# A change to a kernel

A Trainium2 kernel in Tile for eight cores. Each change is traced through the code before it is run; then its result is given, and at the end why.

## The inputs

From the reference program:

~~~python
kernel_name = 'mk_seq_preln_d1_jaxref_r4_3d0f44'
~~~

The reference program's inputs, by name, type and shape, before any split over the cores:

~~~text
L0_attn_hidden_states: bfloat16 [2, 2048, 1024]
L0_attn_wq: bfloat16 [1024, 1024]
L0_attn_bq: bfloat16 [1024]
L0_attn_wk: bfloat16 [1024, 1024]
L0_attn_bk: bfloat16 [1024]
L0_attn_wv: bfloat16 [1024, 1024]
L0_attn_bv: bfloat16 [1024]
L0_attn_wl: bfloat16 [1024, 1024]
L0_attn_bl: bfloat16 [1024]
L0_ffn_gate_w: bfloat16 [8, 1024]
L0_ffn_base_w: bfloat16 [1024, 1024]
L0_ffn_base_b: bfloat16 [1024]
L0_ffn_lora_A: bfloat16 [8, 16, 1024]
L0_ffn_lora_B: bfloat16 [8, 1024, 16]
~~~

## The kernel

This version passes the check below.

~~~python
from concourse import bass, mybir
from concourse.masks import make_identity
from concourse.kernels.custom_comms.mesh import tile_mesh_allgather_device
BF = mybir.dt.bfloat16
F32 = mybir.dt.float32
U32 = mybir.dt.uint32
ACT = mybir.ActivationFunctionType
ALU = mybir.AluOpType
AX = mybir.AxisListType
GROUPS = [list(range(8))]
ALL = ("core_a", "core_b", "hbm")
EPS = 1e-5
NT = 4
def input_shard_spec():
    return {
        "L0_attn_hidden_states": ("core_a", ("core_b", "hbm"), None),
        "L0_attn_wq": (ALL, None),
        "L0_attn_wk": (ALL, None),
        "L0_attn_wv": (ALL, None),
        "L0_ffn_base_w": (ALL, None),
    }
def kernel(tc, ins, outs):
    nc = tc.nc
    x_in = ins["L0_attn_hidden_states"]
    out = outs[0]
    x_flat = x_in[:, :, :].flatten().rearrange("(i p d) -> i p d", p=128, d=1024)
    out_v = out[:, :, :].flatten().rearrange("(r i p d) -> i p r d", r=8, i=NT, p=128, d=1024)
    from contextlib import ExitStack
    with ExitStack() as es:
        P = lambda name, bufs: es.enter_context(tc.sbuf_pool(name=name, bufs=bufs))
        cst = P("cst", 1)
        wk = P("wk", 2)
        stg = P("stg", 2)
        ps_mm = es.enter_context(tc.psum_pool(name="ps_mm", bufs=2))
        ps_t = es.enter_context(tc.psum_pool(name="ps_t", bufs=2))
        ps_s = es.enter_context(tc.psum_pool(name="ps_s", bufs=2))
        ident = cst.tile([128, 128], BF, name="ident")
        make_identity(nc, ident[:])
        xs = [cst.tile([128, 1024], BF, name=f"x{i}") for i in range(NT)]
        wsh = [wk.tile([128, 1024], BF, name="wsh") for n in range(4)]
        wnames = ["L0_attn_wq", "L0_attn_wk", "L0_attn_wv", "L0_ffn_base_w"]
        nc.sync.dma_start(out=wsh[0][:], in_=ins[wnames[0]][:, :])
        nc.scalar.dma_start(out=xs[0][:], in_=x_flat[0])
        nc.sync.dma_start(out=wsh[1][:], in_=ins[wnames[1]][:, :])
        nc.scalar.dma_start(out=xs[1][:], in_=x_flat[1])
        nc.sync.dma_start(out=wsh[2][:], in_=ins[wnames[2]][:, :])
        nc.sync.dma_start(out=wsh[3][:], in_=ins[wnames[3]][:, :])
        for i in range(2, NT):
            nc.sync.dma_start(out=xs[i][:], in_=x_flat[i])
        bias_bc = cst.tile([128, 3, 1024], BF, name="bias_bc")
        for n, bn in enumerate(("L0_attn_bq", "L0_attn_bk", "L0_attn_bv")):
            nc.sync.dma_start(
                out=bias_bc[:, n, :], in_=ins[bn][:].unsqueeze(0).broadcast_to([128, 1024])
            )
        bb_bc = cst.tile([128, 1024], BF, name="bb_bc")
        nc.sync.dma_start(
            out=bb_bc[:], in_=ins["L0_ffn_base_b"][:].unsqueeze(0).broadcast_to([128, 1024])
        )
        la_sb = cst.tile([128, 1024], BF, name="la_sb")
        nc.sync.dma_start(
            out=la_sb[:], in_=ins["L0_ffn_lora_A"][:, :, :].rearrange("e r d -> (e r) d")
        )
        gw_sb = cst.tile([8, 1024], BF, name="gw_sb")
        nc.sync.dma_start(out=gw_sb[:], in_=ins["L0_ffn_gate_w"][:, :])
        lb_sb = cst.tile([128, 8, 8, 16], BF, name="lb_sb")
        for ob in range(8):
            nc.sync.dma_start(
                out=lb_sb[:, ob, :, :],
                in_=ins["L0_ffn_lora_B"][:, ob * 128:(ob + 1) * 128, :].rearrange(
                    "e o r -> o e r"
                ),
            )
        iota8 = cst.tile([128, 8], F32, name="iota8")
        nc.gpsimd.iota(
            iota8[:], pattern=[[1, 8]], base=0, channel_multiplier=0,
            allow_small_or_imprecise_dtypes=True,
        )
        mhalf = cst.tile([128, 1], F32, name="mhalf")
        nc.gpsimd.memset(mhalf[:], -0.5)
        qbd = [cst.tile([128, 32, 4, 32], BF, name=f"qbd{b}") for b in range(2)]
        vbd = [cst.tile([128, 32, 4, 32], BF, name=f"vbd{b}") for b in range(2)]
        for b in range(2):
            nc.gpsimd.memset(qbd[b][:], 0.0)
            nc.gpsimd.memset(vbd[b][:], 0.0)
        wT = [cst.tile([128, 8, 8, 128], BF, name=f"wT{n}") for n in range(4)]
        for n in range(4):
            pt = ps_t.tile([128, 8, 128], BF, name="pt")
            for k in range(8):
                nc.tensor.transpose(pt[:, k, :], wsh[n][:, k * 128:(k + 1) * 128], ident[:])
            wst = wk.tile([128, 8, 128], BF, name="wst")
            nc.vector.tensor_copy(out=wst[:], in_=pt[:])
            tile_mesh_allgather_device(
                tc, wT[n][:].rearrange("p r k o -> p r (k o)"),
                wst[:].rearrange("p k o -> p (k o)"),
                "R p f -> S p R f", replica_groups=GROUPS, stream=f"w{n%2}",
            )
        rga = cst.tile([128, 8, 136], BF, name="rga")
        pt = ps_t.tile([128, 8, 128], BF, name="pt")
        for k in range(8):
            nc.tensor.transpose(pt[:, k, :], la_sb[:, k * 128:(k + 1) * 128], ident[:])
        nc.scalar.copy(out=rga[:, :, 0:128], in_=pt[:])
        pt = ps_t.tile([128, 8, 128], BF, name="pt")
        for k in range(8):
            nc.tensor.transpose(pt[:, k, 0:8], gw_sb[:, k * 128:(k + 1) * 128], ident[0:8, 0:8])
        nc.scalar.copy(out=rga[:, :, 128:136], in_=pt[:, :, 0:8])
        lB = cst.tile([128, 8, 128], BF, name="lB")
        pt = ps_t.tile([128, 8, 128], BF, name="pt")
        for ob in range(8):
            nc.tensor.transpose(
                pt[:, ob, :], lb_sb[:, ob, :, :].rearrange("p e r -> p (e r)"), ident[:]
            )
        nc.scalar.copy(out=lB[:], in_=pt[:])
        def layernorm(src, tag):
            st = wk.tile([128, 2, 6], F32, name=f"st{tag}")
            for c in range(2):
                nc.vector.bn_stats(out=st[:, c, :], in_=src[:, c * 512:(c + 1) * 512])
            mv = wk.tile([128, 2], F32, name=f"mv{tag}")
            nc.vector.bn_aggr(out=mv[:], in_=st[:].rearrange("p a b -> p (a b)"))
            ve = wk.tile([128, 1], F32, name=f"ve{tag}")
            nc.vector.tensor_scalar_add(ve[:], mv[:, 1:2], EPS)
            rs = wk.tile([128, 1], F32, name=f"rs{tag}")
            nc.gpsimd.tensor_tensor(out=rs[:], in0=ve[:], in1=mhalf[:], op=ALU.pow)
            xn = wk.tile([128, 1024], BF, name=f"xn{tag}")
            nc.vector.tensor_scalar(
                out=xn[:], in0=src, scalar1=mv[:, 0:1], scalar2=rs[:],
                op0=ALU.subtract, op1=ALU.mult,
            )
            pt = ps_t.tile([128, 8, 128], BF, name="pt")
            for k in range(8):
                nc.tensor.transpose(pt[:, k, :], xn[:, k * 128:(k + 1) * 128], ident[:])
            return pt
        xnT = [None] * NT
        state = [dict() for _ in range(NT)]
        def ln1(i):
            pt = layernorm(xs[i][:], "a")
            xnT[i] = cst.tile([128, 8, 128], BF, name=f"xnT{i}")
            nc.scalar.copy(out=xnT[i][:], in_=pt[:])
        def proj(i, n):
            raw = wk.tile([128, 1024], BF, name="raw")
            for b in range(2):
                pm = ps_mm.tile([128, 512], F32, name="pm")
                for k in range(8):
                    nc.tensor.matmul(
                        pm[:].rearrange("p (a b) -> p a b", a=4), xnT[i][:, k, :],
                        wT[n][:, 4 * b:4 * b + 4, k, :],
                        start=(k == 0), stop=(k == 7),
                    )
                nc.scalar.copy(out=raw[:, b * 512:(b + 1) * 512], in_=pm[:])
            qb = wk.tile([128, 1024], BF, name="qb")
            nc.gpsimd.tensor_tensor(out=qb[:], in0=raw[:], in1=bias_bc[:, n, :], op=ALU.add)
            tt = wk.tile([128, 32, 32], BF, name=f"tt{n}")
            if n < 2:
                nc.vector.transpose(
                    out=tt[:].rearrange("p s h -> p h s"), in_=qb[:].rearrange("p (h d) -> p h d", h=32)
                )
            else:
                nc.vector.transpose(
                    out=tt[:].rearrange("p s d -> p d s"), in_=qb[:].rearrange("p (t d) -> p d t", t=32)
                )
            state[i][n] = tt
            if n in (0, 2):
                bd = (qbd if n == 0 else vbd)[i % 2]
                for g in range(4):
                    nc.sync.dma_start(
                        out=bd[g * 32:(g + 1) * 32, :, g, :], in_=tt[g * 32:(g + 1) * 32, :, :]
                    )
        def attn(i):
            kt = state[i][1]
            sc = ps_s.tile([128, 32, 32], F32, name="sc")
            for s in range(32):
                nc.tensor.matmul(
                    sc[:, s, :], qbd[i % 2][:, s, :, :].rearrange("p g h -> p (g h)"), kt[:, s, :],
                    start=True, stop=True,
                )
            mx = wk.tile([128, 32], F32, name="mx")
            nc.vector.tensor_reduce(out=mx[:], in_=sc[:], axis=AX.X, op=ALU.max)
            sm = wk.tile([128, 32, 32], F32, name="sm")
            nc.vector.tensor_tensor(
                out=sm[:], in0=sc[:], in1=mx[:].unsqueeze(2).broadcast_to([128, 32, 32]), op=ALU.subtract
            )
            ex = wk.tile([128, 32, 32], BF, name="ex")
            nc.scalar.activation(out=ex[:], in_=sm[:], func=ACT.Exp, scale=float(1.0 / 32 ** 0.5))
            pT = wk.tile([128, 32, 32], BF, name="pT")
            nc.vector.transpose(out=pT[:], in_=ex[:])
            sums = wk.tile([128, 32], F32, name="sums")
            nc.vector.tensor_reduce(out=sums[:], in_=ex[:], axis=AX.X, op=ALU.add)
            rc = wk.tile([128, 32], F32, name="rc")
            nc.vector.reciprocal(rc[:], sums[:])
            rT = wk.tile([128, 32], F32, name="rT")
            nc.vector.transpose(out=rT[:], in_=rc[:])
            state[i]["pT"], state[i]["rT"] = pT, rT
        def ctx(i):
            pT, rT = state[i]["pT"], state[i]["rT"]
            cx = ps_s.tile([128, 32, 32], F32, name="sc")
            for s in range(32):
                nc.tensor.matmul(
                    cx[:, s, :], vbd[i % 2][:, s, :, :].rearrange("p g d -> p (g d)"), pT[:, s, :],
                    start=True, stop=True,
                )
            cs = wk.tile([128, 32, 32], F32, name="sm")
            nc.vector.transpose(out=cs[:], in_=cx[:].rearrange("p s h -> p h s"))
            y = wk.tile([128, 1024], F32, name="y", bufs=1)
            nc.vector.tensor_tensor(
                out=y[:].rearrange("p (h d) -> p h d", h=32), in0=cs[:],
                in1=rT[:].unsqueeze(2).broadcast_to([128, 32, 32]), op=ALU.mult,
            )
            nc.vector.tensor_tensor(out=y[:], in0=y[:], in1=xs[i][:], op=ALU.add)
            yb = wk.tile([128, 1024], F32, name="yb", bufs=1)
            nc.gpsimd.tensor_tensor(out=yb[:], in0=y[:], in1=bb_bc[:], op=ALU.add)
            state[i]["yb"] = yb
            pt = layernorm(y[:], "b")
            zT = wk.tile([128, 8, 128], BF, name="zT")
            nc.scalar.copy(out=zT[:], in_=pt[:])
            state[i]["zT"] = zT
        def ffn(i):
            zT, yb = state[i]["zT"], state[i]["yb"]
            pg = ps_mm.tile([128, 512], F32, name="pm")
            for k in range(8):
                nc.tensor.matmul(
                    pg[:, 0:136], zT[:, k, :], rga[:, k, :], start=(k == 0), stop=(k == 7)
                )
            lg = wk.tile([128, 8], F32, name="lg")
            nc.vector.tensor_copy(out=lg[:], in_=pg[:, 128:136])
            m8 = wk.tile([128, 8], F32, name="m8")
            nc.vector.max(out=m8[:], in_=lg[:])
            ix = wk.tile([128, 8], U32, name="ix")
            nc.vector.max_index(out=ix[:], in_max=m8[:], in_values=lg[:])
            ixf = wk.tile([128, 2], F32, name="ixf")
            nc.vector.tensor_copy(out=ixf[:], in_=ix[:, 0:2])
            dl = wk.tile([128, 1], F32, name="dl")
            nc.vector.tensor_tensor(out=dl[:], in0=m8[:, 1:2], in1=m8[:, 0:1], op=ALU.subtract)
            e2 = wk.tile([128, 1], F32, name="e2")
            nc.scalar.activation(out=e2[:], in_=dl[:], func=ACT.Exp)
            w12 = wk.tile([128, 2], F32, name="w12")
            nc.vector.tensor_scalar(
                out=dl[:], in0=e2[:], scalar1=0.5, scalar2=0.5, op0=ALU.mult, op1=ALU.add
            )
            nc.vector.reciprocal(w12[:, 0:1], dl[:])
            nc.vector.tensor_tensor(out=w12[:, 1:2], in0=w12[:, 0:1], in1=e2[:], op=ALU.mult)
            wf = wk.tile([128, 8], F32, name="wf")
            wf2 = wk.tile([128, 8], F32, name="wf2")
            nc.vector.tensor_scalar(
                out=wf[:], in0=iota8[:], scalar1=ixf[:, 0:1], scalar2=w12[:, 0:1],
                op0=ALU.is_equal, op1=ALU.mult,
            )
            nc.vector.tensor_scalar(
                out=wf2[:], in0=iota8[:], scalar1=ixf[:, 1:2], scalar2=w12[:, 1:2],
                op0=ALU.is_equal, op1=ALU.mult,
            )
            nc.vector.tensor_tensor(out=wf[:], in0=wf[:], in1=wf2[:], op=ALU.add)
            lw = wk.tile([128, 128], BF, name="lw")
            nc.vector.tensor_tensor(
                out=lw[:].rearrange("p (e r) -> p e r", e=8),
                in0=pg[:, 0:128].rearrange("p (e r) -> p e r", e=8),
                in1=wf[:].unsqueeze(2).broadcast_to([128, 8, 16]), op=ALU.mult,
            )
            pt = ps_t.tile([128, 8, 128], BF, name="pt")
            nc.tensor.transpose(pt[:, 0, :], lw[:], ident[:])
            lwT = wk.tile([128, 128], BF, name="lwT")
            nc.scalar.copy(out=lwT[:], in_=pt[:, 0, :])
            ot = stg.tile([128, 1024], BF, name="ot", bufs=4)
            for b in range(2):
                pm = ps_mm.tile([128, 512], F32, name="pm")
                for k in range(8):
                    nc.tensor.matmul(
                        pm[:].rearrange("p (a b) -> p a b", a=4), zT[:, k, :],
                        wT[3][:, 4 * b:4 * b + 4, k, :], start=(k == 0), stop=False,
                    )
                nc.tensor.matmul(
                    pm[:], lwT[:], lB[:, 4 * b:4 * b + 4, :].rearrange("p a b -> p (a b)"),
                    start=False, stop=True,
                )
                nc.vector.tensor_tensor(
                    out=ot[:, b * 512:(b + 1) * 512], in0=pm[:], in1=yb[:, b * 512:(b + 1) * 512],
                    op=ALU.add,
                )
            state[i]["ot"] = ot
        def gather(i):
            rv = wT[i % 3][:].rearrange("p r k o -> p r (k o)")
            tile_mesh_allgather_device(
                tc, rv, state[i]["ot"][:], "R p f -> S p R f", replica_groups=GROUPS, stream=f"o{i%2}",
            )
            nc.sync.dma_start(out=out_v[i], in_=rv)
        for i in range(NT):
            ln1(i)
        for i in range(NT):
            for n in range(3):
                proj(i, n)
            attn(i)
            if i > 0:
                ctx(i - 1)
                ffn(i - 1)
            if i == NT - 1:
                for j in range(NT - 1):
                    gather(j)
        ctx(NT - 1)
        ffn(NT - 1)
        gather(NT - 1)
~~~

## The check

Each version is built for the chip and then run in the instruction-level simulator with its race detector on. The run must end, and the outputs must be finite and agree with the reference within bounds. A version can fail by a data race, a semaphore race, a deadlock, NaN or inf, wrong values, a read of memory that it has not written, or a refusal by the build. The simulator fills memory that was never written with NaN and refuses most reads of bytes that still belong to an earlier tile. Tile gives a tile its slot at its first write; tiles of one tag take their slots in the order in which the code first writes them, while other ready work may be reordered; a deadlock over slots is found when the kernel is built.

## Change 1, to the kernel above

~~~diff
--- before.py
+++ after.py
@@ -1,6 +1,5 @@
 from concourse import bass, mybir
 from concourse.masks import make_identity
-from concourse.kernels.custom_comms.mesh import tile_mesh_allgather_device
 BF = mybir.dt.bfloat16
 F32 = mybir.dt.float32
 U32 = mybir.dt.uint32
@@ -14,7 +13,6 @@
 def input_shard_spec():
     return {
         "L0_attn_hidden_states": ("core_a", ("core_b", "hbm"), None),
-        "L0_attn_wq": (ALL, None),
         "L0_attn_wk": (ALL, None),
         "L0_attn_wv": (ALL, None),
         "L0_ffn_base_w": (ALL, None),
@@ -36,80 +34,43 @@
         ps_s = es.enter_context(tc.psum_pool(name="ps_s", bufs=2))
         ident = cst.tile([128, 128], BF, name="ident")
         make_identity(nc, ident[:])
+        mhalf = cst.tile([128, 1], F32, name="mhalf")
+        nc.gpsimd.memset(mhalf[:], -0.5)
         xs = [cst.tile([128, 1024], BF, name=f"x{i}") for i in range(NT)]
-        wsh = [wk.tile([128, 1024], BF, name="wsh") for n in range(4)]
-        wnames = ["L0_attn_wq", "L0_attn_wk", "L0_attn_wv", "L0_ffn_base_w"]
+        wqn = cst.tile([128, 8, 1024], BF, name="wqn")
+        wq_v = ins["L0_attn_wq"][:, :].rearrange("(a p) d -> a p d", p=128)
+        bias_bc = cst.tile([128, 3, 1024], BF, name="bias_bc")
+        def load_bias(n, bn, eng):
+            eng.dma_start(
+                out=bias_bc[:, n, :], in_=ins[bn][:].unsqueeze(0).broadcast_to([128, 1024])
+            )
+        nc.sync.dma_start(out=xs[0][:], in_=x_flat[0])
+        for a in range(4):
+            nc.sync.dma_start(out=wqn[:, a, :], in_=wq_v[a])
+        wnames = ["L0_attn_wk", "L0_attn_wv", "L0_ffn_base_w"]
+        wsh = [wk.tile([128, 1024], BF, name="wsh", bufs=3) for n in range(3)]
         nc.sync.dma_start(out=wsh[0][:], in_=ins[wnames[0]][:, :])
-        nc.scalar.dma_start(out=xs[0][:], in_=x_flat[0])
+        nc.sync.dma_start(out=xs[1][:], in_=x_flat[1])
+        load_bias(0, "L0_attn_bq", nc.sync)
         nc.sync.dma_start(out=wsh[1][:], in_=ins[wnames[1]][:, :])
-        nc.scalar.dma_start(out=xs[1][:], in_=x_flat[1])
         nc.sync.dma_start(out=wsh[2][:], in_=ins[wnames[2]][:, :])
-        nc.sync.dma_start(out=wsh[3][:], in_=ins[wnames[3]][:, :])
+        for a in range(4, 8):
+            nc.sync.dma_start(out=wqn[:, a, :], in_=wq_v[a])
         for i in range(2, NT):
             nc.sync.dma_start(out=xs[i][:], in_=x_flat[i])
-        bias_bc = cst.tile([128, 3, 1024], BF, name="bias_bc")
-        for n, bn in enumerate(("L0_attn_bq", "L0_attn_bk", "L0_attn_bv")):
-            nc.sync.dma_start(
-                out=bias_bc[:, n, :], in_=ins[bn][:].unsqueeze(0).broadcast_to([128, 1024])
-            )
-        bb_bc = cst.tile([128, 1024], BF, name="bb_bc")
-        nc.sync.dma_start(
-            out=bb_bc[:], in_=ins["L0_ffn_base_b"][:].unsqueeze(0).broadcast_to([128, 1024])
-        )
-        la_sb = cst.tile([128, 1024], BF, name="la_sb")
-        nc.sync.dma_start(
-            out=la_sb[:], in_=ins["L0_ffn_lora_A"][:, :, :].rearrange("e r d -> (e r) d")
-        )
-        gw_sb = cst.tile([8, 1024], BF, name="gw_sb")
-        nc.sync.dma_start(out=gw_sb[:], in_=ins["L0_ffn_gate_w"][:, :])
-        lb_sb = cst.tile([128, 8, 8, 16], BF, name="lb_sb")
-        for ob in range(8):
-            nc.sync.dma_start(
-                out=lb_sb[:, ob, :, :],
-                in_=ins["L0_ffn_lora_B"][:, ob * 128:(ob + 1) * 128, :].rearrange(
-                    "e o r -> o e r"
-                ),
-            )
-        iota8 = cst.tile([128, 8], F32, name="iota8")
-        nc.gpsimd.iota(
-            iota8[:], pattern=[[1, 8]], base=0, channel_multiplier=0,
-            allow_small_or_imprecise_dtypes=True,
-        )
-        mhalf = cst.tile([128, 1], F32, name="mhalf")
-        nc.gpsimd.memset(mhalf[:], -0.5)
+        load_bias(1, "L0_attn_bk", nc.sync)
+        load_bias(2, "L0_attn_bv", nc.sync)
         qbd = [cst.tile([128, 32, 4, 32], BF, name=f"qbd{b}") for b in range(2)]
         vbd = [cst.tile([128, 32, 4, 32], BF, name=f"vbd{b}") for b in range(2)]
-        for b in range(2):
-            nc.gpsimd.memset(qbd[b][:], 0.0)
-            nc.gpsimd.memset(vbd[b][:], 0.0)
         wT = [cst.tile([128, 8, 8, 128], BF, name=f"wT{n}") for n in range(4)]
-        for n in range(4):
+        def wtrans(src, dst, eng):
             pt = ps_t.tile([128, 8, 128], BF, name="pt")
             for k in range(8):
-                nc.tensor.transpose(pt[:, k, :], wsh[n][:, k * 128:(k + 1) * 128], ident[:])
-            wst = wk.tile([128, 8, 128], BF, name="wst")
-            nc.vector.tensor_copy(out=wst[:], in_=pt[:])
-            tile_mesh_allgather_device(
-                tc, wT[n][:].rearrange("p r k o -> p r (k o)"),
-                wst[:].rearrange("p k o -> p (k o)"),
-                "R p f -> S p R f", replica_groups=GROUPS, stream=f"w{n%2}",
-            )
-        rga = cst.tile([128, 8, 136], BF, name="rga")
-        pt = ps_t.tile([128, 8, 128], BF, name="pt")
-        for k in range(8):
-            nc.tensor.transpose(pt[:, k, :], la_sb[:, k * 128:(k + 1) * 128], ident[:])
-        nc.scalar.copy(out=rga[:, :, 0:128], in_=pt[:])
-        pt = ps_t.tile([128, 8, 128], BF, name="pt")
-        for k in range(8):
-            nc.tensor.transpose(pt[:, k, 0:8], gw_sb[:, k * 128:(k + 1) * 128], ident[0:8, 0:8])
-        nc.scalar.copy(out=rga[:, :, 128:136], in_=pt[:, :, 0:8])
-        lB = cst.tile([128, 8, 128], BF, name="lB")
-        pt = ps_t.tile([128, 8, 128], BF, name="pt")
-        for ob in range(8):
-            nc.tensor.transpose(
-                pt[:, ob, :], lb_sb[:, ob, :, :].rearrange("p e r -> p (e r)"), ident[:]
-            )
-        nc.scalar.copy(out=lB[:], in_=pt[:])
+                nc.tensor.transpose(pt[:, k, :], src[:, k * 128:(k + 1) * 128], ident[:])
+            if eng is nc.scalar:
+                eng.copy(out=dst, in_=pt[:])
+            else:
+                eng.tensor_copy(out=dst, in_=pt[:])
         def layernorm(src, tag):
             st = wk.tile([128, 2, 6], F32, name=f"st{tag}")
             for c in range(2):
@@ -120,7 +81,7 @@
             nc.vector.tensor_scalar_add(ve[:], mv[:, 1:2], EPS)
             rs = wk.tile([128, 1], F32, name=f"rs{tag}")
             nc.gpsimd.tensor_tensor(out=rs[:], in0=ve[:], in1=mhalf[:], op=ALU.pow)
-            xn = wk.tile([128, 1024], BF, name=f"xn{tag}")
+            xn = wk.tile([128, 1024], BF, name="xn")
             nc.vector.tensor_scalar(
                 out=xn[:], in0=src, scalar1=mv[:, 0:1], scalar2=rs[:],
                 op0=ALU.subtract, op1=ALU.mult,
@@ -135,8 +96,33 @@
             pt = layernorm(xs[i][:], "a")
             xnT[i] = cst.tile([128, 8, 128], BF, name=f"xnT{i}")
             nc.scalar.copy(out=xnT[i][:], in_=pt[:])
+        def proj_half(i, n, b):
+            if b == 0:
+                state[i][n] = wk.tile([128, 32, 32], BF, name=f"tt{n}", bufs=4 if n == 0 else 2)
+            tt = state[i][n]
+            raw = wk.tile([128, 512], BF, name="rawh")
+            pm = ps_mm.tile([128, 512], F32, name="pm")
+            for k in range(8):
+                nc.tensor.matmul(
+                    pm[:].rearrange("p (a b) -> p a b", a=4), xnT[i][:, k, :],
+                    wT[n][:, 4 * b:4 * b + 4, k, :],
+                    start=(k == 0), stop=(k == 7),
+                )
+            nc.scalar.copy(out=raw[:], in_=pm[:])
+            qb = wk.tile([128, 512], BF, name="qbh")
+            nc.gpsimd.tensor_tensor(
+                out=qb[:], in0=raw[:], in1=bias_bc[:, n, b * 512:(b + 1) * 512], op=ALU.add
+            )
+            if n < 2:
+                nc.vector.transpose(
+                    out=tt[:, :, b * 16:(b + 1) * 16].rearrange("p s h -> p h s"),
+                    in_=qb[:].rearrange("p (h d) -> p h d", h=16),
+                )
+            else:
+                raise AssertionError
         def proj(i, n):
             raw = wk.tile([128, 1024], BF, name="raw")
+            qb = wk.tile([128, 1024], BF, name="qb")
             for b in range(2):
                 pm = ps_mm.tile([128, 512], F32, name="pm")
                 for k in range(8):
@@ -145,9 +131,9 @@
                         wT[n][:, 4 * b:4 * b + 4, k, :],
                         start=(k == 0), stop=(k == 7),
                     )
-                nc.scalar.copy(out=raw[:, b * 512:(b + 1) * 512], in_=pm[:])
-            qb = wk.tile([128, 1024], BF, name="qb")
-            nc.gpsimd.tensor_tensor(out=qb[:], in0=raw[:], in1=bias_bc[:, n, :], op=ALU.add)
+                c = slice(b * 512, (b + 1) * 512)
+                nc.scalar.copy(out=raw[:, c], in_=pm[:])
+                nc.gpsimd.tensor_tensor(out=qb[:, c], in0=raw[:, c], in1=bias_bc[:, n, c], op=ALU.add)
             tt = wk.tile([128, 32, 32], BF, name=f"tt{n}")
             if n < 2:
                 nc.vector.transpose(
@@ -158,12 +144,14 @@
                     out=tt[:].rearrange("p s d -> p d s"), in_=qb[:].rearrange("p (t d) -> p d t", t=32)
                 )
             state[i][n] = tt
-            if n in (0, 2):
-                bd = (qbd if n == 0 else vbd)[i % 2]
-                for g in range(4):
-                    nc.sync.dma_start(
-                        out=bd[g * 32:(g + 1) * 32, :, g, :], in_=tt[g * 32:(g + 1) * 32, :, :]
-                    )
+            if n == 2:
+                to_bd(i, n)
+        def to_bd(i, n):
+            tt, bd = state[i][n], (qbd if n == 0 else vbd)[i % 2]
+            for g in range(4):
+                nc.sync.dma_start(
+                    out=bd[g * 32:(g + 1) * 32, :, g, :], in_=tt[g * 32:(g + 1) * 32, :, :]
+                )
         def attn(i):
             kt = state[i][1]
             sc = ps_s.tile([128, 32, 32], F32, name="sc")
@@ -174,7 +162,7 @@
                 )
             mx = wk.tile([128, 32], F32, name="mx")
             nc.vector.tensor_reduce(out=mx[:], in_=sc[:], axis=AX.X, op=ALU.max)
-            sm = wk.tile([128, 32, 32], F32, name="sm")
+            sm = wk.tile([128, 32, 32], F32, name="sm", bufs=1)
             nc.vector.tensor_tensor(
                 out=sm[:], in0=sc[:], in1=mx[:].unsqueeze(2).broadcast_to([128, 32, 32]), op=ALU.subtract
             )
@@ -197,12 +185,11 @@
                     cx[:, s, :], vbd[i % 2][:, s, :, :].rearrange("p g d -> p (g d)"), pT[:, s, :],
                     start=True, stop=True,
                 )
-            cs = wk.tile([128, 32, 32], F32, name="sm")
-            nc.vector.transpose(out=cs[:], in_=cx[:].rearrange("p s h -> p h s"))
             y = wk.tile([128, 1024], F32, name="y", bufs=1)
+            y3 = y[:].rearrange("p (h d) -> p h d", h=32)
+            nc.vector.transpose(out=y3, in_=cx[:].rearrange("p s h -> p h s"))
             nc.vector.tensor_tensor(
-                out=y[:].rearrange("p (h d) -> p h d", h=32), in0=cs[:],
-                in1=rT[:].unsqueeze(2).broadcast_to([128, 32, 32]), op=ALU.mult,
+                out=y3, in0=y3, in1=rT[:].unsqueeze(2).broadcast_to([128, 32, 32]), op=ALU.mult,
             )
             nc.vector.tensor_tensor(out=y[:], in0=y[:], in1=xs[i][:], op=ALU.add)
             yb = wk.tile([128, 1024], F32, name="yb", bufs=1)
@@ -219,12 +206,12 @@
                 nc.tensor.matmul(
                     pg[:, 0:136], zT[:, k, :], rga[:, k, :], start=(k == 0), stop=(k == 7)
                 )
-            lg = wk.tile([128, 8], F32, name="lg")
-            nc.vector.tensor_copy(out=lg[:], in_=pg[:, 128:136])
+            lg = wk.tile([128, 136], F32, name="lg")
+            nc.scalar.copy(out=lg[:], in_=pg[:, 0:136])
             m8 = wk.tile([128, 8], F32, name="m8")
-            nc.vector.max(out=m8[:], in_=lg[:])
+            nc.vector.max(out=m8[:], in_=lg[:, 128:136])
             ix = wk.tile([128, 8], U32, name="ix")
-            nc.vector.max_index(out=ix[:], in_max=m8[:], in_values=lg[:])
+            nc.vector.max_index(out=ix[:], in_max=m8[:], in_values=lg[:, 128:136])
             ixf = wk.tile([128, 2], F32, name="ixf")
             nc.vector.tensor_copy(out=ixf[:], in_=ix[:, 0:2])
             dl = wk.tile([128, 1], F32, name="dl")
@@ -251,14 +238,14 @@
             lw = wk.tile([128, 128], BF, name="lw")
             nc.vector.tensor_tensor(
                 out=lw[:].rearrange("p (e r) -> p e r", e=8),
-                in0=pg[:, 0:128].rearrange("p (e r) -> p e r", e=8),
+                in0=lg[:, 0:128].rearrange("p (e r) -> p e r", e=8),
                 in1=wf[:].unsqueeze(2).broadcast_to([128, 8, 16]), op=ALU.mult,
             )
             pt = ps_t.tile([128, 8, 128], BF, name="pt")
             nc.tensor.transpose(pt[:, 0, :], lw[:], ident[:])
             lwT = wk.tile([128, 128], BF, name="lwT")
             nc.scalar.copy(out=lwT[:], in_=pt[:, 0, :])
-            ot = stg.tile([128, 1024], BF, name="ot", bufs=4)
+            ot = stg.tile([128, 1024], BF, name="ot", bufs=3)
             for b in range(2):
                 pm = ps_mm.tile([128, 512], F32, name="pm")
                 for k in range(8):
@@ -277,22 +264,107 @@
             state[i]["ot"] = ot
         def gather(i):
             rv = wT[i % 3][:].rearrange("p r k o -> p r (k o)")
-            tile_mesh_allgather_device(
-                tc, rv, state[i]["ot"][:], "R p f -> S p R f", replica_groups=GROUPS, stream=f"o{i%2}",
-            )
+            with tc.collective(
+                replica_groups=GROUPS, shared_outs=[rv], sems=2, stream=f"o{i % 2}"
+            ) as cc:
+                for b in range(1):
+                    inc = cc.remote_dma_broadcast_einops(
+                        rv, state[i]["ot"][:], remote_sem=cc.sems[b], repeat="R p f -> S p R f"
+                    )
+                    cc.wait_inc(cc.sems[b], inc, acquire=[rv])
             nc.sync.dma_start(out=out_v[i], in_=rv)
+        for a in range(2):
+            wtrans(wqn[:, a, :], wT[0][:, a, :, :], nc.scalar)
+        ln1(0)
+        wtrans(wqn[:, 2, :], wT[0][:, 2, :, :], nc.scalar)
+        wtrans(wqn[:, 3, :], wT[0][:, 3, :, :], nc.vector)
+        wst = [wk.tile([128, 8, 128], BF, name="wst", bufs=3) for n in range(3)]
+        wtrans(wsh[0], wst[0][:], nc.scalar)
+        ln1(1)
+        wtrans(wsh[1], wst[1][:], nc.scalar)
+        wtrans(wsh[2], wst[2][:], nc.scalar)
+        wv = [wT[n][:].rearrange("p r k o -> p r (k o)") for n in range(4)]
+        with tc.collective(replica_groups=GROUPS, shared_outs=wv[1:], sems=3, stream="w") as cc:
+            incs = [
+                cc.remote_dma_broadcast_einops(
+                    wv[n + 1], wst[n][:].rearrange("p k o -> p (k o)"), remote_sem=cc.sems[n],
+                    repeat="R p f -> S p R f",
+                ) for n in range(3)
+            ]
+            for n in range(3):
+                cc.wait_inc(cc.sems[n], incs[n], acquire=[wv[n + 1]])
+        proj_half(0, 0, 0)
+        for a in range(4, 8):
+            wtrans(wqn[:, a, :], wT[0][:, a, :, :], nc.scalar if a % 2 else nc.vector)
+        proj_half(1, 0, 0)
+        ln1(2)
+        proj_half(2, 0, 0)
+        ln1(3)
+        proj_half(3, 0, 0)
+        for b in range(2):
+            nc.gpsimd.memset(qbd[b][:].bitcast(F32), 0.0)
+            nc.gpsimd.memset(vbd[b][:].bitcast(F32), 0.0)
+        iota8 = cst.tile([128, 8], F32, name="iota8")
+        nc.gpsimd.iota(
+            iota8[:], pattern=[[1, 8]], base=0, channel_multiplier=0,
+            allow_small_or_imprecise_dtypes=True,
+        )
         for i in range(NT):
-            ln1(i)
-        for i in range(NT):
-            for n in range(3):
-                proj(i, n)
-            attn(i)
-            if i > 0:
-                ctx(i - 1)
-                ffn(i - 1)
-            if i == NT - 1:
-                for j in range(NT - 1):
-                    gather(j)
-        ctx(NT - 1)
-        ffn(NT - 1)
-        gather(NT - 1)
+            proj_half(i, 0, 1)
+        to_bd(0, 0)
+        to_bd(1, 0)
+        bb_bc = cst.tile([128, 1024], BF, name="bb_bc")
+        nc.sync.dma_start(
+            out=bb_bc[:], in_=ins["L0_ffn_base_b"][:].unsqueeze(0).broadcast_to([128, 1024])
+        )
+        la_sb = wk.tile([128, 1024], BF, name="wsh", bufs=3)
+        nc.sync.dma_start(
+            out=la_sb[:], in_=ins["L0_ffn_lora_A"][:, :, :].rearrange("e r d -> (e r) d")
+        )
+        gw_sb = wk.tile([128, 1024], BF, name="wsh", bufs=3)
+        nc.sync.dma_start(out=gw_sb[0:8, :], in_=ins["L0_ffn_gate_w"][:, :])
+        lb_t = wk.tile([128, 1024], BF, name="wsh", bufs=3)
+        lb_sb = lb_t[:].rearrange("o (b e r) -> o b e r", b=8, e=8)
+        for ob in range(8):
+            nc.sync.dma_start(
+                out=lb_sb[:, ob, :, :],
+                in_=ins["L0_ffn_lora_B"][:, ob * 128:(ob + 1) * 128, :].rearrange(
+                    "e o r -> o e r"
+                ),
+            )
+        proj(0, 1)
+        rga = cst.tile([128, 8, 136], BF, name="rga")
+        wtrans(la_sb, rga[:, :, 0:128], nc.scalar)
+        pt = ps_t.tile([128, 8, 128], BF, name="pt")
+        for k in range(8):
+            nc.tensor.transpose(
+                pt[:, k, 0:8], gw_sb[0:8, k * 128:(k + 1) * 128], ident[0:8, 0:8]
+            )
+        nc.scalar.copy(out=rga[:, :, 128:136], in_=pt[:, :, 0:8])
+        lB = cst.tile([128, 8, 128], BF, name="lB")
+        wtrans(lb_t, lB[:], nc.scalar)
+        proj(0, 2)
+        attn(0)
+        proj(1, 1)
+        to_bd(2, 0)
+        ctx(0)
+        proj(1, 2)
+        attn(1)
+        to_bd(3, 0)
+        proj(2, 1)
+        ffn(0)
+        ctx(1)
+        proj(2, 2)
+        attn(2)
+        proj(3, 1)
+        proj(3, 2)
+        attn(3)
+        gather(0)
+        ctx(2)
+        ffn(1)
+        gather(1)
+        ctx(3)
+        ffn(2)
+        gather(2)
+        ffn(3)
+        gather(3)
~~~

### Trace

1. Hunks in order.
 - The helper import is dropped, and `L0_attn_wq` leaves the shard spec, so each core gets all of it.
 - Prologue: new `wqn` [128, 8, 1024] BF, `wsh` with three slots, `wtrans`, and moved loads, memsets and `mhalf`.
 - `layernorm`: tags `xna` and `xnb` become `xn`.
 - New `proj_half` has tags `rawh`, `qbh` and `tt0` (four slots). `proj` adds bias per half, and `to_bd` is split out.
 - `sm` gets one slot, and `ctx` transposes straight into `y`. `lg` grows to 136 columns, and `ot` drops to three slots.
 - Collectives are written out with `tc.collective`, and the main sequence is reordered.

2. Local wq. `wtrans(wqn[:, a, :], wT[0][:, a, :, :], ...)` puts row a*128+o, column k*128+p at [p, a, k, o]. The old gather put core r's `wst[p, k, o]` at [p, r, k, o], so the layout is the same. `proj_half(i, 0, 0)` reads blocks 0..3, all written before `proj_half(0, 0, 0)`. The b=1 halves read blocks 4..7, written by `for a in range(4, 8)`. No unwritten read.

3. `proj_half` shapes. `qb` [128, 512] viewed as 16 × 32 goes to `tt[:, :, b*16:(b+1)*16]` seen as [128, 16, 32]. Each head is one 32-wide run of blocks, as before, and the two calls fill h 0..15 and 16..31. `state[i][0]` keeps the tile; four are live and there are four slots. Closed.

4. Do the block-diagonal buffers get overwritten early? `qbd[0]` takes tile 0, `attn(0)` reads it, then `to_bd(2, 0)`; `qbd[1]` takes tile 1, `attn(1)`, then `to_bd(3, 0)`. `vbd[0]`: `proj(0, 2)`, `ctx(0)`, then `proj(2, 2)`. `vbd[1]`: `proj(1, 2)`, `ctx(1)`, then `proj(3, 2)`. The memsets come before the first `to_bd`; 32·4·32 bf16 is an even count starting on a tile boundary, so the F32 view is whole words of zero. In program order each reader precedes the next writer, and Tile makes that WAR edge.

5. Slots of `yb`, one only. `ctx(2)` writes yb2 before `ffn(1)` has read yb1 in the code. Is there a cycle? The yb2 add waits for `ffn(1)`'s last add. That needs `lwT`, then a `pt` whose first write follows `ctx(2)`'s `pt`. That earlier `pt` needs `xn`, `rs` and y2, but not yb2. The `pow` on GpSimd is ready work that may go ahead of the blocked add. Then y3 waits for the yb2 add, and `ffn(2)` frees yb2 for yb3. The chain ends, so there is no cycle.

6. Other rotations. `pT` and `rT`: `attn(3)` comes with only item 2 still live, so two slots hold. `zT`: zT1 and zT2 are live at `ctx(2)`, and zT3 waits for `ffn(1)`, which precedes it. The fourth `ot` waits for `gather(0)`, which is earlier. `la_sb`, `gw_sb` and `lb_t` reuse `wsh` after the three transposes. `gw_sb` is read only on partitions 0..7, which its DMA writes; `lb_t` is filled over all eight blocks.

7. Collectives. Each of the three weight sends has its own `cc.sems[n]`, and each wait acquires its `wv[n + 1]`. Gather i overwrites `wT[i % 3]` after every projection in program order, and gather 3 rewrites `wT[0]` after `out_v[0]` is sent from it. `shared_outs=[rv]` is what names the buffer peers write; the internals are not printed. No fault shows in these lines.

8. Engines and PSUM. The scalar copy of `pg[:, 0:136]` reads PSUM to an SBUF F32 tile; max then takes 8 columns. The `y3` multiply is in place at identical addresses. PSUM: pm 2 banks, pt 2, sc 2×2, total 8 of 8, as before.

9. SBUF space, since `wqn` is 16384 bytes per partition. cst: ident 256, xs 8192, wqn 16384, bias 6144, qbd and vbd 32768, wT 65536, bb 2048, rga 2176, lB 2048, xnT 8192, sum 143744; iota8 and mhalf add 64 padded.

10. wk, large tags: wsh 6144, wst 6144, xn 4096, rawh 2048, qbh 2048, raw 4096, qb 4096, tt0 8192, tt1 4096, tt2 4096, sm 4096, ex 4096, pT 4096, y 4096, yb 4096, zT 4096, sum 69632. Small tags: statistics 640, mx/sums/rc/rT 1024, lg 1088, the other eight routing tags 512, lw and lwT 1024, sum 4288. stg: `ot` 6144. Total 143744 + 64 + 69632 + 4288 + 6144 = 223872 bytes, about 218.6 KiB.

11. The limit. The Trainium skill's SBUF page gives 224 KiB active per partition on trn2, less 16 KiB of DMA-descriptor scratch, about 208 KiB usable, or 212992 bytes. The same sum for the passing kernel is cst 133504 + 64, wk 65536 + 3264, stg 8192, total 210560: under by 2432. The change adds 13312 net, so it stands 10880 bytes over. Could slots overlap? The cst tiles have distinct names with one slot each, and all pools stay open in one `ExitStack` to the end. No printed line frees `wqn` before the pools close. Only if the scratch were not reserved would 223872 fit under 229376.

12. Weighing. Data flow, slot order, block-diagonal reuse and shapes all close. The one fault found is the space total, met at build on every schedule. The uncertainty is whether the 16 KiB scratch is really withheld. The forecast is a refusal by the build for lack of SBUF.

Verdict before the run: the build refuses it (chance of passing: 42 in 100).

### Result

The version was refused by the build.

~~~text
ValueError: Not enough space for pool "wk" with 72.1875 kb per partition, max_allocated=0 in MemoryType.SB. There was 67.40625 kb per partition left
Pool allocated at kernel.py:34
~~~

## Trying a fix

Steps 10 and 11 found this: `wk` needs 72.1875 kb, their 73920 bytes, against 67.40625 kb left, 69024. `stg` still needs 6144, so 11040 must go. `wqn` holds 16384 until the end, though its last reads precede the `vbd` memsets; the two `vbd` tiles can hold its rows.

~~~diff
--- before.py
+++ after.py
@@ -38,5 +38,9 @@
         nc.gpsimd.memset(mhalf[:], -0.5)
         xs = [cst.tile([128, 1024], BF, name=f"x{i}") for i in range(NT)]
-        wqn = cst.tile([128, 8, 1024], BF, name="wqn")
+        vbd = [cst.tile([128, 32, 4, 32], BF, name=f"vbd{b}") for b in range(2)]
+        wqn = [
+            vbd[a // 4][:, 8 * (a % 4):8 * (a % 4) + 8, :, :].rearrange("p s g h -> p (s g h)")
+            for a in range(8)
+        ]
         wq_v = ins["L0_attn_wq"][:, :].rearrange("(a p) d -> a p d", p=128)
         bias_bc = cst.tile([128, 3, 1024], BF, name="bias_bc")
@@ -47,5 +51,5 @@
         nc.sync.dma_start(out=xs[0][:], in_=x_flat[0])
         for a in range(4):
-            nc.sync.dma_start(out=wqn[:, a, :], in_=wq_v[a])
+            nc.sync.dma_start(out=wqn[a], in_=wq_v[a])
         wnames = ["L0_attn_wk", "L0_attn_wv", "L0_ffn_base_w"]
         wsh = [wk.tile([128, 1024], BF, name="wsh", bufs=3) for n in range(3)]
@@ -56,5 +60,5 @@
         nc.sync.dma_start(out=wsh[2][:], in_=ins[wnames[2]][:, :])
         for a in range(4, 8):
-            nc.sync.dma_start(out=wqn[:, a, :], in_=wq_v[a])
+            nc.sync.dma_start(out=wqn[a], in_=wq_v[a])
         for i in range(2, NT):
             nc.sync.dma_start(out=xs[i][:], in_=x_flat[i])
@@ -62,5 +66,4 @@
         load_bias(2, "L0_attn_bv", nc.sync)
         qbd = [cst.tile([128, 32, 4, 32], BF, name=f"qbd{b}") for b in range(2)]
-        vbd = [cst.tile([128, 32, 4, 32], BF, name=f"vbd{b}") for b in range(2)]
         wT = [cst.tile([128, 8, 8, 128], BF, name=f"wT{n}") for n in range(4)]
         def wtrans(src, dst, eng):
@@ -275,8 +278,8 @@
             nc.sync.dma_start(out=out_v[i], in_=rv)
         for a in range(2):
-            wtrans(wqn[:, a, :], wT[0][:, a, :, :], nc.scalar)
+            wtrans(wqn[a], wT[0][:, a, :, :], nc.scalar)
         ln1(0)
-        wtrans(wqn[:, 2, :], wT[0][:, 2, :, :], nc.scalar)
-        wtrans(wqn[:, 3, :], wT[0][:, 3, :, :], nc.vector)
+        wtrans(wqn[2], wT[0][:, 2, :, :], nc.scalar)
+        wtrans(wqn[3], wT[0][:, 3, :, :], nc.vector)
         wst = [wk.tile([128, 8, 128], BF, name="wst", bufs=3) for n in range(3)]
         wtrans(wsh[0], wst[0][:], nc.scalar)
@@ -296,5 +299,5 @@
         proj_half(0, 0, 0)
         for a in range(4, 8):
-            wtrans(wqn[:, a, :], wT[0][:, a, :, :], nc.scalar if a % 2 else nc.vector)
+            wtrans(wqn[a], wT[0][:, a, :, :], nc.scalar if a % 2 else nc.vector)
         proj_half(1, 0, 0)
         ln1(2)
~~~

With 16384 bytes back, 85408 are left before `wk`; `wk` and `stg` take 80064, leaving 5344. Eight rows of 8·4·32 elements fill both `vbd` tiles exactly. Every `wtrans` of them precedes the memsets in the code, so Tile orders the zeros after the reads. The remaining risk is a fault the refusal hid, in the written-out collectives or the single `yb` slot. Chance of passing: 77 in 100.

The patched version passed the check.

The run confirms that the pools fit and that the outputs agree; nothing was run on a chip. The patch cures the fault for the check and keeps the change's local wq, its other tags and slot counts, and its order. It gives up independence: the `vbd` memsets now wait for the transposes that read the wq rows. The `qbd` tiles, also zeroed after those reads, would serve as well. The exact 5344 bytes left over were not printed by any run.

## Why change 1 failed

What decides is a sum over every open pool, per partition: each tag costs its largest tile times its slots, whether or not the tiles are live at once. The limit comes from the Trainium skill's SBUF page, about 208 KiB usable. Before the change these lines were protected by having no `wqn`: the same sum stood at 210560 bytes, under about 208 KiB.

On a chip. The build refuses this version, so no program exists and nothing reaches a chip.

The trace in hindsight. The forecast of a refusal was right. Steps 9 to 11 decided it, and their sum for `wk` agrees with the message to the byte. `cst` (143744 + 64), the passing total (210560), the net growth (13312) and the excess (10880) hold for the printed tiles. The message's remainder makes the excess 11040; no printed line accounts for the other 160 bytes.

The result settles the doubt in step 12: `cst` and the space left come to 212832 bytes, almost 208 KiB, so the 16 KiB scratch is withheld. The refused version never ran. The patched version did, with the same collectives, slots and order of work as steps 4 to 7 trace, apart from `wqn` in `vbd`, and the check found no fault there.

To carry over. When a change adds or enlarges a tile, a tag or a slot count, sum every open pool per partition, each tag's largest tile times its slots, against about 208 KiB. The passing kernel here had only about 2 KiB to spare.
